# A change to a kernel

A Trainium2 kernel in raw Bass. Each change is traced through the code before it is run; then its result is given, and at the end why.

## The inputs

From the reference program:

~~~python
kernel_name = 'mk_hybrid_d1_jaxref_r8_b0eea7'
~~~

The reference program's inputs, by name, type and shape:

~~~text
L0_attn_a_x: float32 [4, 1024, 128]
L0_attn_a_Wv: float32 [128, 256]
L0_attn_a_bv: float32 [256]
L0_attn_a_Wg: float32 [128, 256]
L0_attn_a_bg: float32 [256]
L0_attn_a_Win: float32 [128, 128]
L0_attn_a_bin_: float32 [128]
L0_attn_a_Wout: float32 [256, 128]
L0_attn_a_bout: float32 [128]
L0_attn_a_g_qq: float32 [128]
L0_attn_a_b_qq: float32 [128]
L0_attn_a_g_qk: float32 [128]
L0_attn_a_b_qk: float32 [128]
L0_attn_a_g_lq: float32 [128]
L0_attn_a_b_lq: float32 [128]
L0_attn_a_g_lk: float32 [128]
L0_attn_a_b_lk: float32 [128]
L0_attn_b_q_w: float32 [16, 64, 128]
L0_attn_b_q_b: float32 [16, 1, 64]
L0_attn_b_k_w: float32 [16, 64, 128]
L0_attn_b_k_b: float32 [16, 1, 64]
L0_attn_b_v_w: float32 [16, 64, 128]
L0_attn_b_v_b: float32 [16, 1, 64]
L0_attn_b_l_w: float32 [128, 1024]
L0_attn_b_l_b: float32 [1, 128]
L0_ffn_Wr: float32 [128, 8]
L0_ffn_W1: float32 [8, 128, 512]
L0_ffn_b1: float32 [8, 512]
L0_ffn_W2: float32 [8, 512, 128]
L0_ffn_b2: float32 [8, 128]
~~~

## The kernel

This version passes the check below. Parts that the changes do not touch are left out, as marked.

~~~python
from contextlib import ExitStack
import concourse.bass as bass
from concourse import mybir
F32 = mybir.dt.float32
F32R = mybir.dt.float32r
BF16 = mybir.dt.bfloat16
U32 = mybir.dt.uint32
I32 = mybir.dt.int32
ALU = mybir.AluOpType
ACT = mybir.ActivationFunctionType
X_AXIS = mybir.AxisListType.X
P = 128
B = 4
S = 1024
T = S // P
HALF = 512
GROUP = 32
INNER = 256
EH = INNER // P
E = 8
CAP = int(S / E * 1.25)
HID = 512
HC = HID // P
SLOTS = E * CAP
ST = SLOTS // P
HEADS = 16
HD = 64
PAIRS = HEADS // 2
EPS = 1e-5
NEWTON = 3
SKIPPED = float(4 * B * SLOTS)
WQ, WQ2, WK, WV = 0, P, 2 * P, 3 * P
def bass_hybrid(nc, x, wv, bv, wg, win, wout, bout, cols_a, wr, w1, b1, w2, b2, wqkv, bqk, bvv, wl, bl, out):
    with ExitStack() as keep:
        def sb(name, shape, dt=F32, stack=keep):
            return stack.enter_context(nc.sbuf_tensor(name, shape, dt))
        def sem(name):
            return keep.enter_context(nc.semaphore(name))
        bank = keep.enter_context(nc.psum_tensor("bank", [P, 8, HALF], F32))
        xres = sb("xres", [P, B * T, P])
        xhat = sb("xhat", [P, T, P])
        xhat_r = sb("xhat_r", [P, T, P])
        xT = sb("xT", [P, S])
        xT_r = sb("xT_r", [P, S])
        ident = sb("ident", [P, P])
        stats = sb("stats", [P, B * T, 6])
        meanvar = sb("meanvar", [P, B * T, 2])
        rstd = sb("rstd", [P, B * T])
        half_var = sb("half_var", [P, B * T])
        varp = sb("varp", [P, B * T])
        newton = sb("newton", [P, B * T])
        shift = sb("shift", [P, B * T])
        magic = sb("magic", [P, B * T], I32)
        warm = sb("warm", [P, 1])
        warmed = sem("warmed")
        w1_sb = sb("w1_sb", [P, E, HID])
        w2_sb = sb("w2_sb", [P, E, HC, P])
        b1_sb = sb("b1_sb", [P, E * HC])
        b2_sb = sb("b2_sb", [P, E])
        wr_sb = sb("wr_sb", [P, E])
        before = sb("before", [P, P], BF16)
        ones = sb("ones", [P, P], BF16)
        rev = sb("rev", [P, E])
        rowbase = sb("rowbase", [P, B, E])
        slot_no = sb("slot_no", [P, CAP])
        bl_sb = sb("bl_sb", [P, P])
        bout_sb = sb("bout_sb", [P, P])
        wl_sb = sb("wl_sb", [P, PAIRS, P])
        bqk_sb = sb("bqk_sb", [P, PAIRS, 3])
        bvv_sb = sb("bvv_sb", [P, PAIRS, P])
        wqkv_sb = sb("wqkv_sb", [P, PAIRS, 4 * P])
        xslots = nc.dram_tensor("xslots", [B * SLOTS, P], F32, kind="Internal").ap()
        owners = nc.dram_tensor("owners", [B * SLOTS, 2], F32, kind="Internal").ap()
        yslots = nc.dram_tensor("yslots", [B * SLOTS, P], F32, kind="Internal").ap()
        load_x0 = [sem("load_x00"), sem("load_x01")]
        load_x = sem("load_x")
        load_a = sem("load_a")
        load_w = sem("load_w")
        load_f = sem("load_f")
        load_r = sem("load_r")
        load_c = sem("load_c")
        a_split = sem("a_split")
        c_bias = sem("c_bias")
        consts = sem("consts")
        magic_set = sem("magic_set")
        pool_step = sem("pool_step")
        dve_step = sem("dve_step")
        zeroed = sem("zeroed")
        la_xhat, la_tr, la_xT, la_hi, la_lo = (sem(n) for n in ("la_xhat", "la_tr", "la_xT", "la_hi", "la_lo"))
# ... lines 90 to 95 stand in the diff
        a_feat, a_vbias, a_u, a_at = sem("a_feat"), sem("a_vbias"), sem("a_u"), sem("a_at")
        a_state, a_gated, a_res = sem("a_state"), sem("a_gated"), sem("a_res")
        f_lg, f_pos, f_str, f_h, f_y, f_ytr = (sem(n) for n in ("f_lg", "f_pos", "f_str", "f_h", "f_y", "f_ytr"))
        f_sub, f_exp, f_m, f_idx = sem("f_sub"), sem("f_exp"), sem("f_m"), sem("f_idx")
        f_kept = sem("f_kept")
        f_plc = sem("f_plc")
        f_xs, f_ha, f_ya, f_ys = (sem(n) for n in ("f_xs", "f_ha", "f_ya", "f_ys"))
        f_sc, f_ld, f_st, f_comb = (sem(n) for n in ("f_sc", "f_ld", "f_st", "f_comb"))
        f_ga = [sem("f_ga0"), sem("f_ga1")]
        f_gq = [sem(f"f_gq{q}") for q in range(4)]
        f_gb = [sem("f_gb0"), sem("f_gb1")]
        c_dup = [sem("c_dup0"), sem("c_dup1")]
        c_first, c_second = ([sem(f"{n}{h}") for h in range(2)] for n in ("c_first", "c_second"))
        c_proj, c_hi, c_pev = (sem(n) for n in ("c_proj", "c_hi", "c_pev"))
        c_low, c_high, c_phalf, g_half = sem("c_low"), sem("c_high"), sem("c_phalf"), sem("g_half")
        c_qk, c_max, c_exp, c_vs, c_av = (sem(n) for n in ("c_qk", "c_max", "c_exp", "c_vs", "c_av"))
        c_ctx = [sem("c_ctx0"), sem("c_ctx1")]
        c_out, c_res = sem("c_out"), sem("c_res")
        m_xhat, m_tr, m_xT = (sem(n) for n in ("m_xhat", "m_tr", "m_xT"))
        g_full, g_free, g_xhat, g_exp, g_chosen, g_idx = (sem(n) for n in ("g_full", "g_free", "g_xhat", "g_exp", "g_chosen", "g_idx"))
        g_sc, g_ld, g_st, g_comb = (sem(n) for n in ("g_sc", "g_ld", "g_st", "g_comb"))
        g_ga = [sem("g_ga0"), sem("g_ga1")]
        g_late = sem("g_late")
        la_warm, la_half = sem("la_warm"), sem("la_half")
        t_hi, t_lo, t_oh = sem("t_hi"), sem("t_lo"), sem("t_oh")
        t_own, t_ld, t_w, t_sum, t_res = (sem(n) for n in ("t_own", "t_ld", "t_w", "t_sum", "t_res"))
        t_rows, t_ahi, t_alo = sem("t_rows"), sem("t_ahi"), sem("t_alo")
        stored = sem("stored")
        waits = sem("waits")
        def hold(engine, s, value):
            engine.wait_ge(s, value)
            engine.sem_inc(waits, 1)
        class Steps:
            def __init__(self, engine, s):
                self.engine, self.sem, self.n = engine, s, 0
            def wait(self):
                self.engine.wait_ge(self.sem, self.n)
            def done(self, ins):
                self.n = self.n + 1
                ins.then_inc(self.sem, 1)
            def then(self, ins):
                self.done(ins)
                self.wait()
        per_row = {
            a_xproj: 2, a_gproj: 4, a_vproj: 4, a_lktr: 2, a_sq: 2, a_sl: 2, a_kv: 4, a_o: 4, a_out: 2,
            a_xs: 2, a_gs: 4, a_v: 4, a_lkt: 2, a_usq: 2, a_feat: 3, a_lq: 1, a_vbias: 4, a_u: 2, a_at: 2, a_state: T - 1,
            a_gated: 4, a_res: 2,
            f_lg: 1, f_pos: 1, f_str: 3, f_h: E, f_y: E, f_ytr: 3, f_sub: 1, f_exp: 1, f_m: 1, f_idx: 1,
            f_xs: 3, f_ha: E, f_ya: E, f_ys: 3, f_ld: 16, f_st: 16, f_comb: 2 * T,
        }
        LN_ROUTE, LN_MAIN, LN_NEXT, LN_BESIDE = 0, 5, 2, 4
        N_ROUTE, N_MAIN = T, [3 * T, 3 * T, 0, 2 * T]
        def shift_vector(v, step, c0, done, n=T):
            c = slice(c0, c0 + n)
            step.wait()
            nc.vector.scalar_tensor_tensor(out=shift[:, c], in0=meanvar[:, c, 0], scalar=-1.0, in1=rstd[:, c],
                                           op0=ALU.mult, op1=ALU.mult).then_inc(done, 1)
        def a_stats_vector(v, step, row):
            stats_vector(v, step, N_MAIN[row], row, range(T))
            aggr_vector(v, step, N_MAIN[row])
        RSTD_PIECES = 3 + 3 * NEWTON
        def rstd_piece(v, step, c0, n, i):
            c = slice(c0, c0 + n)
            y, z = rstd[:, c], newton[:, c]
            step.wait()
            if i == 0:
                step.done(nc.vector.tensor_scalar(varp[:, c], meanvar[:, c, 1], EPS, None, ALU.add))
            elif i == 1:
                step.done(nc.vector.tensor_scalar(half_var[:, c], varp[:, c], -0.5, None, ALU.mult))
                step.done(nc.vector.tensor_scalar(z.bitcast(I32), varp[:, c].bitcast(I32), 1, None, ALU.arith_shift_right))
            elif i == 2:
                step.done(nc.vector.tensor_tensor(y.bitcast(I32), magic[:, c], z.bitcast(I32), ALU.subtract))
            elif i % 3 == 0:
                step.done(nc.vector.tensor_tensor(z, y, y, ALU.mult))
            elif i % 3 == 1:
                step.done(nc.vector.tensor_tensor(z, z, half_var[:, c], ALU.mult))
            else:
                step.done(nc.vector.scalar_tensor_tensor(out=y, in0=z, scalar=1.5, in1=y, op0=ALU.add, op1=ALU.mult))
        def second_rstd_piece(v, step, i):
            if i == RSTD_PIECES:
# ... lines 176 to 224 left out
        def xT_scalar(a, row, bk):
            for h in range(2):
                c = slice(h * HALF, (h + 1) * HALF)
# ... lines 228 to 230 left out
                nc.scalar.activation(xT_hi[:, c], xT[:, c], ACT.Copy).then_inc(la_hi, 1)
        def xT_lo_vector(v, row):
            for h in range(2):
                c = slice(h * HALF, (h + 1) * HALF)
                v.wait_ge(la_hi, 2 * row + h + 1)
                nc.vector.tensor_tensor(xT_lo[:, c], xT[:, c], xT_hi[:, c].bitcast(F32), ALU.subtract).then_inc(la_lo, 1)
# ... lines 237 to 250 left out
        def route_turn_scalar(a, k, bk):
            for h in range(2):
                a.wait_ge(lf_tr, 2 * k + h + 1)
                nc.scalar.activation(xT_r[:, h * HALF:(h + 1) * HALF], bank[:, bk + h, :], ACT.Copy).then_inc(lf_xT, 1)
        def cols(i, n=P):
            return slice(i * n, (i + 1) * n)
# ... lines 257 to 264 left out
        nmax, rsum, rinv, rk = (sb(n, [P, T], stack=stage_f) for n in ("nmax", "rsum", "rinv", "rk"))
# ... lines 266 to 279 left out
        POS_A, POS_F = (5, HALF - T * E), (1, 0)
# ... lines 281 to 323 left out
        def experts_tensor(pe, m, beside, residual=None, turned=TR, begun=False, following=None):
# ... lines 325 to 354 left out
            if following is not None:
# ... lines 356 to 358 left out
            for bk, lo, hi in turned if following is None else TR_AHEAD:
# ... lines 360 to 386 left out
        def first_norm_scalar(a):
            def beside(e):
                if e == E:
                    for h in range(2):
                        c = slice(h * HALF, (h + 1) * HALF)
# ... lines 392 to 448 left out
        def choose_vector(v, step, m):
# ... lines 450 to 456 left out
            for k in range(2):
# ... lines 458 to 460 left out
                step.then(nc.vector.tensor_reduce(rk[:], key[:], X_AXIS, ALU.max))
                step.then(nc.vector.tensor_tensor(oh[:, k], key[:], over_e(rk[:]), ALU.is_equal))
# ... lines 463 to 530 left out
        def scatter_in_attention(p, m, next_row=None):
            r = m + 2
            hold(p, f_idx, m + 1)
            hold(p, a_vproj, 4 * r + 4)
            scatter(p, m, [0])
            hold(p, a_lktr, 2 * r + 2)
            scatter(p, m, [1])
            hold(p, a_sq, 2 * r + 2)
            scatter(p, m, [2])
            for h in range(2):
                hold(p, a_sl, 2 * r + h + 1)
                scatter(p, m, [3 + h])
            for k in range(2):
                hold(p, a_kv, 4 * r + 2 * k + 1)
                scatter(p, m, [5 + k])
            for k in range(4):
                hold(p, a_o, 4 * r + k + 1)
                scatter(p, m, [7 + k])
                if k == 1 and next_row is not None:
                    bias_gpsimd(p, next_row)
            for h in range(2):
                hold(p, a_out, 2 * r + h + 1)
                scatter(p, m, [11 + h])
        def scatter_in_next(p, m):
            r = m + 3
            hold(p, a_xproj, 2 * r + 2)
            scatter(p, m, [13])
            for k in range(2):
                hold(p, a_gproj, 4 * r + 2 * k + 2)
                scatter(p, m, [14 + k])
        def beside_expert(p, i):
            hold(p, f_h, E + i + 1)
        def gather(p, step, m, b):
            hold(p, f_comb, 2 * T * m)
            step.then(nc.gpsimd.tensor_copy(row_g[:].rearrange("p k t -> p (k t)"),
                                            row_ring[:, bass.ds(b, 1), :].rearrange("p a c -> p (a c)")))
            hold(p, f_st, 16 * (m + 1))
            for q in range(4):
                for k in range(2):
                    beside_expert(p, 11 + 2 * q + k)
                    for t in (2 * q, 2 * q + 1):
                        nc.gpsimd.indirect_dma_start(out=yg[:, k, t, :], out_offset=None, in_=yslots[:, :],
                                                     in_offset=bass.IndirectOffsetOnAxis(ap=row_g[:, k, t:t + 1], axis=0),
                                                     bounds_check=B * SLOTS - 1, oob_is_err=False).then_inc(f_gq[q], 16)
        def load_slots(sp, m, b):
            hold(sp, f_st, 16 * m)
            hold(sp, f_sc, 256 * m)
            sp.dma_start(slots_sb[:], xslots[bass.ds(b * SLOTS, SLOTS), :].rearrange("(i p) c -> p i c", p=P)).then_inc(f_ld, 16)
        def store_slots(sp, m, b):
            hold(sp, f_ys, 3 * (m + 1))
            sp.dma_start(yslots[bass.ds(b * SLOTS, SLOTS), :].rearrange("(i p) c -> p i c", p=P), slots_sb[:]).then_inc(f_st, 16)
        stage_a = ExitStack()
        xhat_r1 = sb("xhat_r1", [P, T, P], stack=stage_a)
        xT_hi, xT_lo = (sb(n, [P, S], F32R, stack=stage_a) for n in ("xT_hi", "xT_lo"))
        wa_sb = sb("wa_sb", [P, P + 2 * INNER], stack=stage_a)
        wa_hi, wa_lo = (sb(n, [P, P + 2 * INNER], F32R, stack=stage_a) for n in ("wa_hi", "wa_lo"))
        WG, WVA = P, P + INNER
        wout_sb = sb("wout_sb", [P, EH, P], stack=stage_a)
        bv_sb = sb("bv_sb", [P, INNER], stack=stage_a)
        ca = sb("ca", [P, 11], stack=stage_a)
        m_quad = sb("m_quad", [P, P], stack=stage_a)
        m_lin = sb("m_lin", [P, P], stack=stage_a)
        base = sb("base", [P, S], stack=stage_a)
        qqT, qkT, lqT, lkT = (sb(n, [P, S], stack=stage_a) for n in ("qqT", "qkT", "lqT", "lkT"))
        gateT = sb("gateT", [P, EH, S], stack=stage_a)
        vact = sb("vact", [P, T, INNER], stack=stage_a)
        lk = sb("lk", [P, T, P], stack=stage_a)
        relu_m = sb("relu_m", [P, S], stack=stage_a)
        attnT = sb("attnT", [P, S], stack=stage_a)
        state = sb("state", [P, T, INNER], stack=stage_a)
        V_BANK = [6, 7, 0, 1]
        KV_BANK = [6, 6, 7, 7, 4, 4, 5]
        slots2, slots3 = (buf[:].rearrange("p t c -> p (t c)")[:, 0:SLOTS].rearrange("p (i c) -> p i c", c=P) for buf in (vact, state))
        def a_tensor(pe, row, route=None, places=None, turn=False, slots=None):
            r = row + 1
            for h in range(2):
                pe.wait_ge(la_hi, 2 * row + h + 1)
                x_hi, x_lo, o = xT_hi[:, cols(h, HALF)], xT_lo[:, cols(h, HALF)], bank[:, 1 - h, :]
                nc.tensor.matmul(o, wa_hi[:, 0:P], x_hi, start=True, stop=False)
                nc.tensor.matmul(o, wa_lo[:, 0:P], x_hi, start=False, stop=False)
                pe.wait_ge(la_lo, 2 * row + h + 1)
# ... lines 612 to 622 stand in the diff
                else:
                    pe.wait_ge(a_xs, 2 * r + 2)
                for t in range(4 * half, 4 * half + 4):
                    x_hi, x_lo, o = xT_hi[:, cols(t)], xT_lo[:, cols(t)], bank[:, V_BANK[t // 2], cols(t % 2, INNER)]
                    nc.tensor.matmul(o, x_hi, wa_hi[:, WVA:], start=True, stop=False)
                    nc.tensor.matmul(o, x_hi, wa_lo[:, WVA:], start=False, stop=False)
                    ins = nc.tensor.matmul(o, x_lo, wa_hi[:, WVA:], start=False, stop=True)
                    if t % 2:
                        ins.then_inc(a_vproj, 1)
            gate(1)
            if places is not None:
                positions(pe, places + 1, POS_A)
            values(0)
            if places is not None:
                pe.wait_ge(f_kept, places + 1)
            gate(0)
            values(1)
            pe.wait_ge(a_gs, 4 * r + 4)
            pe.wait_ge(a_feat, 3 * r + 1)
            for t in range(T):
                ins = nc.tensor.transpose(bank[:, 4 + t // 4, cols(t % 4)], lkT[:, cols(t)], ident[:])
                if t % 4 == 3:
                    ins.then_inc(a_lktr, 1)
            pe.wait_ge(a_feat, 3 * r + 3)
            for t in range(T):
                ins = nc.tensor.matmul(bank[:, 2 + t // 4, cols(t % 4)], qkT[:, cols(t)], qqT[:, cols(t)],
                                       start=True, stop=True)
                if t % 4 == 3:
                    ins.then_inc(a_sq, 1)
            pe.wait_ge(a_lq, r + 1)
            pe.wait_ge(a_vbias, 4 * r + 4)
            for t in range(T):
                ins = nc.tensor.matmul(bank[:, t // 4, cols(t % 4)], lkT[:, cols(t)], lqT[:, cols(t)],
                                       start=True, stop=True)
                if t % 4 == 3:
                    ins.then_inc(a_sl, 1)
            pe.wait_ge(a_v, 4 * r + 4)
            pe.wait_ge(a_lkt, 2 * r + 2)
            for t in range(T - 1):
                ins = nc.tensor.matmul(bank[:, KV_BANK[t], cols(t % 2, INNER)], lk[:, t, :], vact[:, t, :],
                                       start=True, stop=True)
                if t % 2 or t == T - 2:
                    ins.then_inc(a_kv, 1)
            pe.wait_ge(a_at, 2 * r + 2)
            for e in range(EH):
                for t in range(T):
                    o = bank[:, (2 if e == 0 else 0) + t // 4, cols(t % 4)]
                    ins = nc.tensor.matmul(o, vact[:, t, cols(e)], attnT[:, cols(t)], start=True, stop=(t == 0))
                    if t > 0:
                        if e == 0:
                            pe.wait_ge(a_state, 7 * r + t)
                        ins = nc.tensor.matmul(o, state[:, t, cols(e)], lqT[:, cols(t)], start=False, stop=True)
                    if t % 4 == 3:
                        ins.then_inc(a_o, 1)
                if e == 0 and route is not None:
                    route_turn_tensor(pe, route, LN_BESIDE)
            if turn:
                pe.wait_ge(a_gated, 4 * r + 2)
                a_turn_tensor(pe, row + 1, LN_NEXT)
            if route is not None:
                pe.wait_ge(load_r, 16)
                logits_tensor(pe, route, 5)
            if slots is not None:
                pe.wait_ge(a_state, 7 * (r + 1))
                pe.wait_ge(a_gated, 4 * r + 2)
                slots_tensor(pe, slots, slots_sb, TR)
            pe.wait_ge(a_gated, 4 * r + 4)
            for t in range(T):
                for e in range(EH):
                    ins = nc.tensor.matmul(bank[:, 6 + t // 4, cols(t % 4)], gateT[:, e, cols(t)], wout_sb[:, e, :],
                                           start=(e == 0), stop=(e == EH - 1))
                if t % 4 == 3:
                    ins.then_inc(a_out, 1)
        def a_scalar(a, row, route=None, turn=False):
            r = row + 1
            for h in range(2):
                a.wait_ge(a_xproj, 2 * r + h + 1)
                nc.scalar.activation(base[:, cols(h, HALF)], bank[:, 1 - h, :], ACT.Silu, bias=ca[:, 2:3]).then_inc(a_xs, 1)
            for n, e in enumerate((1, 0)):
                for h in range(2):
                    a.wait_ge(a_gproj, 4 * r + 2 * n + h + 1)
                    nc.scalar.activation(gateT[:, e, cols(h, HALF)], bank[:, 4 - 2 * e + h, :], ACT.Silu,
# ... lines 705 to 714 left out
            for h in range(2):
                a.wait_ge(a_u, 2 * r + h + 1)
                nc.scalar.activation(relu_m[:, cols(h, HALF)], relu_m[:, cols(h, HALF)], ACT.Square).then_inc(a_usq, 1)
            if route is not None:
# ... lines 719 to 721 left out
            if route is not None:
# ... lines 723 to 725 left out
            if route is not None:
# ... lines 727 to 735 left out
        def a_vector(v, step, row, route=None, places=None):
            r = row + 1
            def beside(i):
                if route is not None:
# ... lines 740 to 747 left out
            if places is not None:
                kept_vector(v, step, places + 1, POS_A)
            if route is not None:
# ... lines 751 to 766 left out
            for h in range(2):
                v.wait_ge(a_sq, 2 * r + h + 1)
                nc.vector.scalar_tensor_tensor(
                    out=relu_m[:, cols(h, HALF)].rearrange("p (t c) -> p t c", c=P),
# ... lines 771 to 774 left out
            for h in range(2):
                v.wait_ge(a_sl, 2 * r + h + 1)
                step.done(nc.vector.tensor_tensor(
                    attnT[:, cols(h, HALF)].rearrange("p (t c) -> p t c", c=P),
# ... lines 779 to 781 left out
            for h in range(2):
                v.wait_ge(a_usq, 2 * r + h + 1)
                nc.vector.tensor_tensor(attnT[:, cols(h, HALF)], relu_m[:, cols(h, HALF)], attnT[:, cols(h, HALF)],
# ... lines 785 to 799 left out
            for e in range(EH):
                if e == 1 and row == 1:
                    a_stats_vector(v, step, 3)
                for h in range(2):
                    v.wait_ge(a_o, 4 * r + 2 * e + h + 1)
                    nc.vector.tensor_tensor(gateT[:, e, cols(h, HALF)], bank[:, (2 if e == 0 else 0) + h, :],
                                            gateT[:, e, cols(h, HALF)], ALU.mult).then_inc(a_gated, 1)
            if row == 0:
                a_stats_vector(v, step, 2)
            if route is not None:
# ... lines 810 to 812 left out
            if route is not None:
# ... lines 814 to 837 left out
        def rows(h):
            return slice(h * HD, (h + 1) * HD)
# ... lines 840 to 858 left out
        def project(pe, pi, k, bk):
# ... lines 860 to 867 left out
            if k < 4:
                c = (WK, WK, WQ, WQ2)[k]
                for h in range(2):
                    ins = nc.tensor.matmul(bank[rows(h), bk, :], wqkv_sb[:, row, c + h * HD:c + (h + 1) * HD], xT_c[:, cols(k % 2, HALF)],
                                           start=True, stop=True)
            else:
                for t in range(4):
                    for h in range(2):
                        ins = nc.tensor.matmul(bank[rows(h), bk, cols(t)], xT_c[:, cols(8 * (k - 4) + 2 * t + h, HD)],
# ... lines 877 to 880 left out
        def pj_bank(g):
            if split(g):
                return bank[:, PJ[0]:PJ[0] + 2, 0:HALF // 2]
            return bank[:, PJ[0], :].rearrange("p (b c) -> p b c", c=HALF // 2)
        def project_piece(g, r, first, t):
# ... lines 886 to 888 left out
            if k < 4:
                c = (WK, WK, WQ, WQ2)[k]
                n = HALF // 2 if split(g) else HALF
                for h in range(2):
                    ins = nc.tensor.matmul(bank[rows(h), PJ[0] + t, 0:n], wqkv_sb[rows(r), row, c + h * HD:c + (h + 1) * HD],
                                           xT_c[rows(r), k % 2 * HALF + t * n:k % 2 * HALF + (t + 1) * n], start=first, stop=not first)
                return ins
            bk, i, n = (PJ[0] + t // 2, t % 2, 2) if split(g) else (PJ[0], t, 4)
            for h in range(2):
                ins = nc.tensor.matmul(bank[rows(h), bk, cols(i)], xT_c[rows(r), cols(8 * (k - 4) + 2 * t + h, HD)],
                                       wqkv_sb[rows(r), row, WV:WV + P], start=first and i == 0, stop=not first and i == n - 1)
            return ins
        def out_piece(g, r, first, t):
            pi, k = g // T - 1, g % T - 6
            bk, i, n = (PJ[0] + t // 2, t % 2, 2) if split(g) else (PJ[0], t, 4)
            for h in range(2):
                ins = nc.tensor.matmul(bank[rows(h), bk, cols(i)], ctxT[pi % 2][rows(r), cols(8 * k + 2 * t + h, HD)],
# ... lines 906 to 911 left out
        def out_tensor(pe, pi, n, bk):
# ... lines 913 to 915 left out
            for t in range(4):
                for h in range(2):
                    ins = nc.tensor.matmul(bank[rows(h), bk, cols(t)], ctxT[pi % 2][:, cols(8 * n + 2 * t + h, HD)], wl_sb[:, pi % PAIRS, :],
# ... lines 919 to 928 left out
        def qk_evac(a, pi, k, src):
# ... lines 930 to 933 left out
            dst = (kst if k < 2 else qst)[par][:, cols(k % 2, HALF)].rearrange("p (b c) -> p b c", c=HALF // 2)
            c, scale = ((2, 1.0), (2, 1.0), (0, HD ** -0.5), (1, HD ** -0.5))[k]
# ... lines 936 to 941 left out
        def score_part(pe, g, h, half):
# ... lines 943 to 956 left out
            for c in range(2):
                ins = nc.tensor.matmul(bank[rows(c), SC[h][n], :], kk[r, cols(2 * j + c, HD)], qst[pi % 2][r, cols(n, HALF)],
# ... lines 959 to 964 left out
        def context_part(pe, g, r, n, first):
            j, s = g % T, g % 2
            for h in range(2):
                ins = nc.tensor.matmul(bank[rows(h), CX[n], :], vsc[s][rows(r), rows(h)], prob[g % 3][h][rows(r), cols(n, HALF)],
# ... lines 969 to 988 left out
        def score_exp(a, g):
# ... lines 990 to 992 left out
            for h in range(2):
                a.wait_ge(c_max, 2 * g + h + 1)
                nc.scalar.activation(prob[g % 3][h][:].rearrange("p (n c) -> p n c", c=HALF), bank[:, SC[h][0]:SC[h][0] + 2, :],
                                     ACT.Exp, bias=nmx[:, 2 * s + h:2 * s + h + 1],
                                     accum_out=zsum[:, 2 * s + h:2 * s + h + 1]).then_inc(c_exp, 1)
        def scale_v(v, step, g):
# ... lines 999 to 1003 left out
            nc.vector.tensor_tensor(vsc[s][:].rearrange("p (h c) -> p h c", c=HD),
                                    vst[pi % 2][:, j, :].rearrange("p (h c) -> p h c", c=HD),
                                    zinv[:, 2 * s:2 * s + 2].unsqueeze(2).to_broadcast([P, 2, HD]), ALU.mult).then_inc(c_vs, 1)
        def ctx_low_vector(v, pi):
# ... lines 1008 to 1010 left out
            nc.vector.tensor_copy(ctxT[pi % 2][:, cols(0, HALF)], bank[:, CX[0], :]).then_inc(c_ctx[0], 1)
        def ctx_high_scalar(a, pi):
# ... lines 1013 to 1015 left out
            nc.scalar.activation(ctxT[pi % 2][:, cols(1, HALF)], bank[:, CX[1], :], ACT.Copy).then_inc(c_ctx[1], 1)
# ... lines 1017 to 1051 left out
        def turned(bk, lo, hi, src, r):
            for t in range(lo, hi):
                for c in range(2):
                    ins = nc.tensor.matmul(bank[rows(c), bk, cols(2 * t + r, HD)], src(t)[rows(r), rows(c)], ident[rows(r), rows(r)],
                                           start=True, stop=True)
            return ins
        def chunk_piece(pe, g, r, first, q):
# ... lines 1059 to 1072 left out
            elif kind == "lg":
                for t in (2 * q, 2 * q + 1):
                    for h in range(2):
                        ins = nc.tensor.matmul(bank[rows(h), bk, t * E:(t + 1) * E], xT_r[rows(r), cols(2 * t + h, HD)], wr_sb[rows(r), :],
                                               start=first and t == 0, stop=not first and t == T - 1)
            elif kind == "pos":
# ... lines 1079 to 1083 left out
                for t in (range(3) if q == 0 else range(3, T - 1)):
                    for c in range(2):
                        ins = nc.tensor.matmul(pos[rows(c), t + 1:T, :], ones[rows(r), rows(c)],
                                               chosen[rows(r), t:t + 1, :].to_broadcast([HD, T - 1 - t, E]),
                                               start=False, stop=not first and t == T - 2)
            elif kind == "up":
                e = i // 2
                for h in range(2):
                    ins = nc.tensor.matmul(bank[rows(h), bk, cols(q, CAP)], w1_sb[rows(r), e, cols(4 * (i % 2) + 2 * q + h, HD)],
# ... lines 1093 to 1099 left out
        def chunk_scalar(a, g):
# ... lines 1101 to 1110 left out
            if kind == "xr":
                nc.scalar.activation(xT_r[:, cols(i, HALF)], src, ACT.Copy).then_inc(g_free, 1)
            elif kind == "ln":
                nc.scalar.activation(xTs[(b + 1) % 2][:, cols(i, HALF)], src, ACT.Copy).then_inc(g_free, 1)
# ... lines 1115 to 1139 left out
        def newton_vector(v, step, c0, rounds, first, n=T):
            c = slice(c0, c0 + n)
# ... lines 1142 to 1195 left out
        def f_route_vector(v, step, b, piece):
# ... lines 1197 to 1199 left out
            def best(k, p_now):
# ... lines 1201 to 1203 left out
                step.then(nc.vector.tensor_reduce(rk[:], key[:], X_AXIS, ALU.max))
                step.then(nc.vector.tensor_tensor(oh[:, k], key[:], over_e(rk[:]), ALU.is_equal))
# ... lines 1206 to 1386 left out
        def c_scalar(a):
            for k in range(4):
                qk_evac(a, 0, k, bank[:, FIRST_PJ[k], :].rearrange("p (b c) -> p b c", c=HALF // 2))
# ... lines 1390 to 1404 left out
        def c_vector(v, step):
            v.wait_ge(load_c, 48)
            bq = bqk_sb[:, :, 0:2]
            nc.vector.tensor_scalar(bq, bq, HD ** -0.5, None, ALU.mult).then_inc(c_bias, 1)
# ... lines 1409 to 1411 left out
            for h in range(2):
                v_evac(v, 0, 4 + h, bank[:, FIRST_PJ[4 + h], :].rearrange("p (b c) -> p b c", c=HALF // 2))
# ... lines 1414 to 1430 left out
            for n in range(2):
                out_vector(v, NPAIRS - 1, n, bank[:, PJ[n], :].rearrange("p (b c) -> p b c", c=HALF // 2))
# ... lines 1433 to 1440 left out
        def store_third(sp, h):
            hold(sp, g_comb, 2 * T * B - 4 * (1 - h))
            r = slice((B - 2) * S + h * HALF, (B - 2) * S + (h + 1) * HALF)
            sp.dma_start(out[r, :].rearrange("(t p) c -> p t c", p=P),
                         xres[:, (B - 2) * T + 4 * h:(B - 2) * T + 4 * h + 4, :]).then_inc(stored, 16)
        def first_swap(sp):
            for half, done in enumerate((c_first, c_second)):
                hold(sp, c_hi, 1 + half)
                for h in range(2):
                    sp.dma_start(kst2[0][rows(1 - h), cols(half, HALF)], kst[0][rows(h), cols(half, HALF)]).then_inc(done[h], 16)
        def c_sync(sp):
            first_swap(sp)
            store_slots(sp, 3, 2)
            for g in range(LAST + 1):
# ... lines 1455 to 1458 left out
                slots = slice(fb * SLOTS, (fb + 1) * SLOTS)
# ... lines 1460 to 1546 left out
        def split_last(p, step):
            hold(p, lf_xhat, 2 * B)
            for h in range(2):
                t = slice(4 * h, 4 * h + 4)
# ... lines 1551 to 1657 left out
        def spread_tensor(pe, m):
            pe.wait_ge(t_lo, 2)
            for t in range(T):
                pe.wait_ge(t_oh, t + 1)
                for bk, lo, hi in SPREAD:
                    for part in (xh_hi, xh_lo):
                        ins = nc.tensor.matmul(bank[:, bk, 0:(hi - lo) * P], part[:, t, :],
                                               oh_t[t][:, lo * P:hi * P],
                                               start=(t == 0 and part is xh_hi), stop=(t == T - 1 and part is xh_lo))
# ... lines 1667 to 1687 left out
        def _(sp):
# ... lines 1689 to 1722 left out
            for h in range(2):
# ... lines 1724 to 1726 left out
                r = slice((B - 1) * S + h * HALF, (B - 1) * S + (h + 1) * HALF)
# ... lines 1728 to 1732 left out
        def _(p):
# ... lines 1734 to 1751 left out
            for g in range(P // GROUP):
                r = slice(g * GROUP, (g + 1) * GROUP)
# ... lines 1754 to 1763 left out
            nc.gpsimd.tensor_tensor(wa_lo[:], wa_sb[:], wa_hi[:].bitcast(F32), ALU.subtract).then_inc(a_split, 1)
# ... lines 1765 to 1792 left out
        def _(a):
# ... lines 1794 to 1796 left out
            nc.scalar.activation(wa_hi[:], wa_sb[:], ACT.Copy).then_inc(a_split, 1)
# ... lines 1798 to 1872 left out
def kernel(**inputs):
# ... lines 1874 to 1882 left out
    def pairs(c, swap):
        w, b = get(f"attn_b_{c}_w").reshape(PAIRS, 2, HD, P), get(f"attn_b_{c}_b").reshape(PAIRS, 2, HD)
        w, b = (w[:, ::-1], b[:, ::-1]) if swap else (w, b)
        return w.reshape(PAIRS, P, P).transpose(2, 0, 1), b.reshape(PAIRS, P).T
    parts = [pairs(c, swap) for c, swap in (("q", False), ("q", True), ("k", False), ("v", False))]
# ... lines 1888 to 1903 left out
~~~

## The check

Each version is built for the chip and then run in the instruction-level simulator with its race detector on. The run must end, and the outputs must be finite and agree with the reference within bounds. A version can fail by a data race, a semaphore race, a deadlock, NaN or inf, wrong values, a read of memory that it has not written, or a refusal by the build. The simulator fills memory that was never written with NaN and refuses most reads of bytes that still belong to an earlier tile.

## Change 1, to the kernel above

~~~diff
--- before.py
+++ after.py
@@ -90,6 +90,7 @@
         lf_xhat, lf_tr, lf_xT = (sem(n) for n in ("lf_xhat", "lf_tr", "lf_xT"))
         la_rstd, lf_rstd = sem("la_rstd"), sem("lf_rstd")
         a_bias, a_lq = sem("a_bias"), sem("a_lq")
+        a_ghalf = sem("a_ghalf")
         a_xproj, a_gproj, a_vproj, a_lktr = sem("a_xproj"), sem("a_gproj"), sem("a_vproj"), sem("a_lktr")
         a_sq, a_sl, a_kv, a_o, a_out = sem("a_sq"), sem("a_sl"), sem("a_kv"), sem("a_o"), sem("a_out")
         a_xs, a_gs, a_v, a_lkt, a_usq = sem("a_xs"), sem("a_gs"), sem("a_v"), sem("a_lkt"), sem("a_usq")
@@ -612,11 +613,18 @@
                 nc.tensor.matmul(o, wa_hi[:, 0:P], x_lo, start=False, stop=True).then_inc(a_xproj, 1)
             def gate(e):
                 c = slice(WG + e * P, WG + (e + 1) * P)
-                for h in range(2):
-                    x_hi, x_lo, o = xT_hi[:, cols(h, HALF)], xT_lo[:, cols(h, HALF)], bank[:, 4 - 2 * e + h, :]
-                    nc.tensor.matmul(o, wa_hi[:, c], x_hi, start=True, stop=False)
-                    nc.tensor.matmul(o, wa_lo[:, c], x_hi, start=False, stop=False)
-                    nc.tensor.matmul(o, wa_hi[:, c], x_lo, start=False, stop=True).then_inc(a_gproj, 1)
+                for swap in range(2):
+                    if swap:
+                        pe.wait_ge(a_ghalf, 2 * row + 2 - e)
+                    for w, x in ((wa_hi, xT_hi), (wa_lo, xT_hi), (wa_hi, xT_lo)):
+                        for k in range(2):
+                            h, rk = (k + swap) % 2, slice(k * HD, (k + 1) * HD)
+                            ins = nc.tensor.matmul(bank[:, 4 - 2 * e + h, :], w[rk, c], x[rk, cols(h, HALF)],
+                                                   start=(swap == 0 and x is xT_hi and w is wa_hi), stop=(swap == 1 and x is xT_lo))
+                            if swap and x is xT_lo:
+                                ins.then_inc(a_gproj, 1)
+                    if swap == 0:
+                        ins.then_inc(a_ghalf, 1)
             def values(half):
                 if half == 0:
                     pe.wait_ge(a_res, 2 * r)
~~~

### Trace

1. The diff, in its order.
 - Hunk 1 adds one semaphore, `a_ghalf`.
 - Hunk 2 rewrites the body of `gate(e)` in `a_tensor`. Three 128-partition matmuls per half become two passes (`swap` 0 and 1) over two 64-partition row slices `rk`. Banks are `4 - 2 * e + h`: 2 and 3 for e=1, 4 and 5 for e=0. Start and stop flags, the place of the `a_gproj` increments and a wait on `a_ghalf` change. Operands remain `wa_hi`, `wa_lo`, `xT_hi` and `xT_lo`.

2. Who touches `a_ghalf`? Only PE: `ins.then_inc(a_ghalf, 1)` after pass 0, and `pe.wait_ge(a_ghalf, 2 * row + 2 - e)` before pass 1. It is not in `per_row`. So a name outside `per_row` counts from zero at row 0, and `2 * row` is the matching form. The calls are `gate(1)` and then `gate(0)`.
 - Row 0: `gate(1)` brings it to 1 and waits for 1; `gate(0)` brings it to 2 and waits for 2.
 - Row 1: 3 and 3, then 4 and 4.
 - Row 3: 7 and 7, then 8 and 8.

 Each wait follows its own increment in PE order and needs exactly the total so far, so neither a hang nor an early pass arises from it.

3. Does the wait cover both tiles of pass 0? In pass 0, k=0 gives h=0 on partitions 0-63 and k=1 gives h=1 on partitions 64-127. The last matmul is k=1 with `xT_lo`, and it carries the increment. The Trainium skill's TensorE page states that matmuls start and complete in program order, so an increment on the last one covers the k=0 ones too. In pass 1, k=0 goes to h=1 and k=1 goes to h=0, so each bank changes row tile only after the wait. Within a pass, the two row tiles write different banks. The PSUM page warns of two row tiles writing one bank at the same time; the swap and this wait keep that apart.

4. Are the accumulation flags right? For e=1, bank 2 gets in pass 0 `start=True` from (hi, hi, k=0), then (lo, hi) and (hi, lo), all with start False. In pass 1 it gets three k=1 products with start False, the last with stop True. Bank 3 is the mirror image. Each bank has one start and one stop, and each of the three products is summed over both halves of the contraction, six matmuls per bank. The start is the first write into its own bank and clears only that bank. The sum is therefore the one that the old three matmuls formed.

5. Are operands written before they are read? `x[rk, cols(h, HALF)]` is a partition slice of the same tensors. The loop at the head of `a_tensor` waits `la_hi` and `la_lo` for both halves before `gate` is called. Column slice `c` is 128 wide and the moving width is 512, one bank. Slices start at partitions 0 and 64, legal row starts. `wa_hi` and `wa_lo` are read over the same columns as before. The passing `project_piece` also slices both operands by `rows(r)`, 64 partitions.

6. Does the new order disturb the bank neighbours? `gate(0)` touches bank 5 earlier within itself than before, since k=1 of pass 0 reaches it in the second matmul. Bank 5 also holds the positions (`POS_A` is `(5, ...)`), and `pe.wait_ge(f_kept, places + 1)` stands in front of the whole `gate(0)` call. So that use ends first whichever half comes first.

7. Now the `a_gproj` count. The increment sits under `if swap and x is xT_lo`, which holds for k=0 and k=1 of the third product of pass 1: two per call, four per row, equal to `a_gproj: 4` in `per_row`. The totals are unchanged.

8. But which bank does each increment announce? With swap=1, `h = (k + swap) % 2`.
 - k=0: h=1, so the first increment is attached to the matmul into bank `4 - 2 * e + 1`.
 - k=1: h=0, so the second increment is attached to the matmul into bank `4 - 2 * e`.

 The old code incremented for h=0 first and h=1 second.

9. What does the reader assume? In `a_scalar`, which the diff leaves alone: `for n, e in enumerate((1, 0))`, `for h in range(2)`, `a.wait_ge(a_gproj, 4 * r + 2 * n + h + 1)`, then an activation with input `bank[:, 4 - 2 * e + h, :]`. Take row 0, so r=1, and e=1, n=0, h=0. The wait is for 5. The semaphore stands at 4 for the preceding row, so the first increment of `gate(1)` meets it. That increment comes from the completed matmul into bank 3. The activation then reads bank 2.

10. Is bank 2 complete by then through anything else? Its last write is the k=1 `xT_lo` matmul, issued right after the one that incremented and completing after it. It accumulates 512 columns into bank 2 across all 128 output partitions. ScalarE's wait is met without it. `a_ghalf` covers only pass 0 and ScalarE does not wait on it. The earlier wait on `a_xproj` precedes `gate` altogether. Nothing printed orders that matmul before the read.

11. The other trips. For h=1 the wait is for 6, the second increment; by then bank 3 is long finished, so that read is ordered. For e=0, h=0 the wait is for 7, met by the matmul into bank 5, while bank 4's last accumulation is open. The pattern repeats in every row, up to row 3 with r=4: the wait of 17 is met by bank 3's matmul and bank 2 is read. It depends on no flag of the call, since `gate(1)` and `gate(0)` always run.

12. What would it look like? The PSUM page says TensorE writing and ScalarE reading one bank and quadrant at once is a `PSUM_COLLISION`, and here the same bytes are both written and read. Missing the last correction term alone would change values only slightly, so a value check is the weaker signal. The access pair itself is unordered on every schedule.

13. Weighing: the `a_ghalf` count, flags, operands and bank 5 order all close. The swapped announcement order does not: the first `a_gproj` increment of each gate speaks for h=1 while ScalarE takes it for h=0. The forecast is that the race detector reports the PE write against the ScalarE read of bank 2 in the first row's `gate(1)`.

Verdict before the run: it fails with a data race (chance of passing: 4 in 100).

### Result

The version failed with a data race.

~~~text
PsumBankConflict: PSUM bank conflict (core 0): Activation READ(bank) and the earlier PE WRITE(bank) both use PSUM bank 2, partitions 0-31, and nothing orders them: the earlier instruction is PE instruction #26 and engine Activation is only synchronized with PE instructions through #25.
Prior Instruction I-8589 :  PE Matmult out=[dt.float32@bank_set+1024:[[4096, 128], [1, 512]]] in=[dt.float32r@xT_lo_set+65536:[[1024, 64], [1, 512]], dt.float32r@wa_hi_set+41216:[[640, 64], [1, 128]]] start_tensor_calc=False stop_tensor_calc=True tile_size=(64, 128) tile_position=(64, 0)  update:S[a_gproj]++1
Current Instruction I-1660 : ACT Activation wait:S[a_gproj]>=5 out=[dt.float32@gateT_set+1024:[[2048, 128], [1, 512]]] in=[dt.float32@bank_set+1024:[[4096, 128], [1, 512]], dt.float32@ca_set+1:[[11, 128], [1, 1]], 1, 0] func=ActivationFunctionType.Silu  update:S[a_gs]++1
~~~

## Trying a fix

Step 9 found it. The message's PE instruction #26 is the row-tile (64, 0) matmul that ends bank 2; `S[a_gproj]>=5` is met by #25, which ends bank 3. Issuing h=0 first in both passes restores the order that `a_scalar` assumes, for both gates.

~~~diff
--- before.py
+++ after.py
@@ -618,6 +618,7 @@
                         pe.wait_ge(a_ghalf, 2 * row + 2 - e)
                     for w, x in ((wa_hi, xT_hi), (wa_lo, xT_hi), (wa_hi, xT_lo)):
-                        for k in range(2):
-                            h, rk = (k + swap) % 2, slice(k * HD, (k + 1) * HD)
+                        for h in range(2):
+                            k = (h + swap) % 2
+                            rk = slice(k * HD, (k + 1) * HD)
                             ins = nc.tensor.matmul(bank[:, 4 - 2 * e + h, :], w[rk, c], x[rk, cols(h, HALF)],
                                                    start=(swap == 0 and x is xT_hi and w is wa_hi), stop=(swap == 1 and x is xT_lo))
~~~

Pass 0 is unchanged. Pass 1 issues h=0 on rows 64-127, then h=1 on rows 0-63, so increments 5 and 6 announce banks 2 and 3, and 7 and 8 announce banks 4 and 5. `a_ghalf` still stands between the passes, so row tiles change banks only after it. Counts and flags stay. The remaining risk is a later fault that this stop hid, such as a neighbour of the half-height matmuls. Chance of passing: 90 in 100.

The patched version passed the check.

The run confirms the order of announcement: with h=0 first, both bank 2 and bank 3 end before their `a_gproj` counts, and `gate(0)` gets the same order for banks 4 and 5. The patch cures the fault in both calls and gives up nothing: row tiles, the `a_ghalf` wait and the counts stay. The patched version was not run on a chip. The risk of a hidden second fault that the forecast named did not come about in this check.

## Why change 1 failed

Of PE's matmuls, an increment of a counting semaphore speaks only for the one that carries it and for those before it in PE order. The old body looped `for h in range(2)`, so count order and bank order were the same and `a_scalar` needed no other guard.

A chip could be harmed too, where the write and the read overlap in time: the PSUM page measures TensorE writing while ScalarE reads one bank and quadrant as `PSUM_COLLISION`, mostly with wrong data for the reader; not run here.

The trace in hindsight. The forecast was right, and steps 8 to 10 decided it; they hold.

The failing run settles that the checker sees the unordered pair of the first row's `gate(1)`. The e=0 pair of step 11 was not reported, since the run stopped at the first; the patched version orders it by the same loop. Step 2 inferred from the printed `la_hi` wait that a name outside `per_row` counts from zero; the patched version, which keeps the `a_ghalf` waits and ran to its end, agrees with that.

To carry over. When a loop around matmuls is reordered or its index is permuted, list for each increment of a counting semaphore the banks that are finished by the matmul that carries it and by those before it, and check that they include the bank that each waiting engine reads at that count.
